# A change to a kernel

A Trainium2 kernel in raw Bass. Each change is traced through the code before it is run; then its result is given, and at the end why.

## The inputs

The reference program's inputs, by name, type and shape:

~~~text
L0_attn_x: float32 [4, 2048, 256]
L0_attn_sin: float32 [1369, 16]
L0_attn_cos: float32 [1369, 16]
L0_attn_w_qkv: float32 [256, 768]
L0_attn_b_qkv: float32 [768]
L0_attn_w_proj: float32 [256, 256]
L0_attn_b_proj: float32 [256]
L0_ffn_w_gate: float32 [704, 256]
L0_ffn_w_up: float32 [704, 256]
L0_ffn_w_down: float32 [256, 704]
~~~

## The kernel

This version passes the check below. Parts that the changes do not touch are left out, as marked.

~~~python
from contextlib import ExitStack
import concourse.bass as bass
from concourse import mybir
F32 = mybir.dt.float32
BF16 = mybir.dt.bfloat16
I32 = mybir.dt.int32
ALU = mybir.AluOpType
ACT = mybir.ActivationFunctionType
AX = mybir.AxisListType
P = 128
B, N, C = 4, 2048, 256
H, DH = 16, 16
HALF = DH // 2
G = B * H
ROPE = 1369
PRE = N - ROPE
FF = 704
FH = FF // 2
BLK = 16
CT = C // P
CHUNK = 512
CHUNKS = N // CHUNK
NCH = B * CHUNKS
KT = N // P
TILES = B * KT
SCALE = 0.25
EPS = 1e-5
PARTS = 3
STACK = 6 * DH
ROWS = STACK + PARTS
UNROLL = 4
FK = [(0, 128), (128, 128), (256, FH - 256)]
BELOW = 1.0 + 2.0 ** -22
# ... lines 34 to 41 stand in the diff
    def __init__(self, eng, i):
        self.eng, self.i, self.products = eng, i, {}
    def __mul__(self, k):
        if k not in self.products:
            self.products[k] = self.eng.snap(self.i * k)
        return self.products[k]
class At:
    def __init__(self, i, c):
        self.i, self.c, self.u = i, c, c % UNROLL
    def times(self, k, plus=0):
        return self.i * (UNROLL * k) + (self.c * k + plus)
    def back(self, steps):
        return At(self.i, self.c - steps)
    def static(self, c):
        return isinstance(self.i, int) and self.c == c
    def quad(self, k, plus=0):
        return self.i * k + (self.c // UNROLL * k + plus)
def wait_after(eng, sem, value):
    if not isinstance(value, int) or value > 0:
        eng.wait_ge(sem, value)
def run_steps(eng, total, stages):
    longest = max(lag for lag, _ in stages)
    first = -(-(longest + UNROLL) // UNROLL) * UNROLL
    last = total // UNROLL * UNROLL
    def straight(s):
        for lag, fn in stages:
            if 0 <= s - lag < total:
                fn(At(0, s - lag))
    if last - first < UNROLL:
        first = last = total + longest
    for s in range(first):
        straight(s)
    if last > first:
        with eng.Fori(0, (last - first) // UNROLL) as register:
            i = Turn(eng, register)
            for u in range(UNROLL):
                for lag, fn in stages:
# ... lines 79 to 91 stand in the diff
    with ctx:
        def sb(name, shape, dt=F32):
            return ctx.enter_context(nc.sbuf_tensor(name, shape, dt))
# ... lines 95 to 101 stand in the diff
        v_all = sb("v_all", [P, B * H * KT * DH])
        wgT = sb("wgT", [P, CT, FF])
        wuT = sb("wuT", [P, CT, FF])
        wdT = sb("wdT", [P, 6, C])
        wp = sb("wp", [P, CT, C])
        bp_bc = sb("bp_bc", [P, C])
# ... lines 108 to 111 left out
        def carve():
            at = [0]
            def take(words, pattern=None, dt=F32, **dims):
                a = arena[:, at[0]:at[0] + words]
                at[0] += words
                assert at[0] <= arena_words
                if dt != F32:
                    a = a.bitcast(dt)
                return a.rearrange(pattern, **dims) if pattern else a
            return take
        take = carve()
# ... lines 123 to 131 left out
        bqk = take(4)
        bv_bc = take(C)
        WB = (6 * C + 6 * C + 2 * FF) // BLK
        take = carve()
        w_nat = take(WB * BLK)
        w_xn = take(WB * BLK)
        w_m = take(WB * BLK)
        w_am, w_sc, w_inv = take(WB), take(WB), take(WB)
        take = carve()
        qs = [take(N // 2, dt=BF16) for _ in range(4)]
        ks = [take(N // 2, dt=BF16) for _ in range(4)]
        pt = [take(N) for _ in range(2)]
        vs = [take(KT * 32, "p (t d) -> p t d", t=KT) for _ in range(2)]
        ost = [take(CHUNK) for _ in range(2)]
        mx = [take(KT * CHUNKS, "p (q c) -> p q c", c=CHUNKS) for _ in range(2)]
# ... lines 147 to 153 stand in the diff
        y_r = [take(C) for _ in range(4)]
        x1_r = [take(C) for _ in range(4)]
        xh_r = [take(C) for _ in range(4)]
        xm_r = [take(C) for _ in range(2)]
        xhT_r = [take(C, "p (c t) -> p c t", c=CT) for _ in range(2)]
        y2_r = [take(C) for _ in range(4)]
# ... lines 160 to 163 left out
        sum1, sum2, var1, var2 = (take(4) for _ in range(4))
        x_am, x_sc, x_inv = ([take(C // BLK) for _ in range(2)] for _ in range(3))
        h_am, h_sc, h_inv = ([take(FF // BLK) for _ in range(2)] for _ in range(3))
        hh_r = [v_all[:, i * FF:(i + 1) * FF] for i in range(4)]
        hm_r = [v_all[:, (4 + i) * FF:(5 + i) * FF] for i in range(2)]
        e_r = [v_all[:, (6 + i) * FF:(7 + i) * FF] for i in range(2)]
# ... lines 170 to 178 stand in the diff
        qk_psum, qk_out, v_psum, v_out = (sem(n) for n in ("qk_psum", "qk_out", "v_psum", "v_out"))
        rot_ready, rotsin, t1_done, qr_done, p1_done, r1_done, p2_done, parts_ready = (sem(n) for n in (
# ... lines 181 to 192 stand in the diff
        y2_done, y2_step, std2_done, ln2_step, o_done = (sem(n) for n in ("y2_done", "y2_step", "std2_done", "ln2_step", "o_done"))
        wg_n = w_nat[:, 0:6 * C].rearrange("p (r c) -> p r c", c=C)
        wu_n = w_nat[:, 6 * C:12 * C].rearrange("p (r c) -> p r c", c=C)
        wd_n = w_nat[:, 12 * C:].rearrange("p (r f) -> p r f", f=FF)
        LEFT = FF - 5 * P
        block = ctx.enter_context(nc.Block())
        @block.sync
        def _(sp):
            for dst, src in ((wg_n, w_gate), (wu_n, w_up)):
                sp.dma_start(dst[:, 0:5, :], src[0:5 * P, :].rearrange("(r p) c -> p r c", p=P)).then_inc(wffn_in, 16)
# ... lines 203 to 216 left out
            def load_x(n):
                wait_after(sp, v_psum, n.times(2, -2))
                sp.dma_start(xt[n.u % 2], xT.rearrange("(c p) t -> p c t", p=P)[:, :, bass.ds(n.times(CHUNK), CHUNK)]
                             ).then_inc(xt_in[n.u % 2], 16)
            def store_parts(n):
                sp.wait_ge(parts_ready, n.times(1, 1))
                for j in range(PARTS):
                    dst = qk_dram[n.quad(1)].rearrange("m j s h d t -> j (s h d) m t")
                    sp.dma_start(dst[j, :, :, n.u * CHUNK:(n.u + 1) * CHUNK], part[n.u % 2][:, j]
                                 ).then_inc(parts_out[n.u % 2], 16)
# ... lines 227 to 260 stand in the diff
            with sp.Fori(1, B) as b:
                with sp.Fori(0, KT // 4) as q:
                    for c in range(4):
                        load_tile(b, q, c)
        @block.tensor
        def _(pe):
# ... lines 267 to 269 left out
            for nat in (wg_n, wu_n):
                for ct in range(CT):
                    for r0, nr in ((0, 4), (4, 2)):
                        wait_after(pe, wt_out, n - 3)
                        for r in range(r0, r0 + nr):
                            rows = min(P, FF - r * P)
                            mm = nc.tensor.transpose(ps[:, n % 4, (r - r0) * P:(r - r0) * P + rows],
# ... lines 277 to 289 left out
            def project(n):
                p = n.u % 2
                pe.wait_ge(xt_in[p], n.quad(32, 16 * (n.u // 2 + 1)))
                for m in range(4):
                    wait_after(pe, qk_out, n.times(4, m - 3))
                    for c in range(CT):
                        mm = nc.tensor.matmul(ps[:, m, :], wqk[:, c, m * P:(m + 1) * P], xt[p][:, c],
                                              start=(c == 0), stop=(c == CT - 1))
                    mm.then_inc(qk_psum, 1)
                for v in range(2):
                    wait_after(pe, v_out, n.times(2, v - 1))
                    for t in range(2):
                        for c in range(CT):
                            mm = nc.tensor.matmul(ps[:, 4 + v, t * C:(t + 1) * C],
                                                  xt[p][:, c, (2 * v + t) * P:(2 * v + t + 1) * P], wv[:, c],
                                                  start=(c == 0), stop=(c == CT - 1))
                    mm.then_inc(v_psum, 1)
            run_steps(pe, NCH, [(0, project)])
            pe.wait_ge(b_const, 2)
# ... lines 309 to 327 stand in the diff
            def t_tile(g, kb, qb):
# ... lines 329 to 375 stand in the diff
            pe.wait_ge(s_done, G * TILES_S)
            def proj(n):
                pe.wait_ge(att_n, n.times(1, 1))
                wait_after(pe, y_done, n.times(1))
                for ct in range(CT):
                    mm = nc.tensor.matmul(ps[:, 0, 0:C], at_r[n.u][:, ct], wp[:, ct], start=(ct == 0), stop=(ct == CT - 1))
                mm.then_inc(proj_psum, 1)
            def xT_tile(n):
                pe.wait_ge(xh_done, n.times(1, 1))
                wait_after(pe, hT_out, n.times(2, -4))
                for ct in range(CT):
                    mm = nc.tensor.transpose(ps[:, 1, ct * P:(ct + 1) * P], xh_r[n.u][:, ct * P:(ct + 1) * P], ident[:, :])
                mm.then_inc(xhT_psum, 1)
            def gate_up(n):
                pe.wait_ge(xhT_out, n.times(1, 1))
                for hf in range(2):
                    wait_after(pe, h_done, n.times(2, hf - 1))
                    for ct in range(CT):
                        for w, bank in ((wgT, 2 + 2 * hf), (wuT, 3 + 2 * hf)):
                            mm = nc.tensor.matmul(ps[:, bank, 0:FH], xhT_r[n.u % 2][:, ct], w[:, ct, hf * FH:(hf + 1) * FH],
# ... lines 396 to 417 left out
        def _(act):
# ... lines 419 to 425 left out
            for hf in range(2):
                for r in range(CT):
# ... lines 428 to 431 left out
                    nc.scalar.activation(wdT[0:nf, 3 * hf + 2, r * P:(r + 1) * P], ps[0:nf, n % 4, 2 * P:3 * P],
                                         ACT.Copy).then_inc(wt_out, 1)
                    n += 1
            act.wait_ge(wa_in, 64)
            act.wait_ge(prep, 4)
            act.wait_ge(wt_out, 12)
            def qk_out_of_psum(n):
                p = n.u % 2
                wait_after(act, t1_done, n.times(1, -1))
# ... lines 441 to 447 stand in the diff
                    nc.scalar.activation(rot[p][a:a + 64], q_f[p][b:b + 64], ACT.Copy).then_inc(rot_ready, 1)
            run_steps(act, NCH, [(0, qk_out_of_psum)])
# ... lines 450 to 495 stand in the diff
                nc.scalar.activation(x1_r[n.u], y_r[n.u], ACT.Identity, bias=shift1[:, n.u:n.u + 1],
                                     scale=rstd1[:, n.u:n.u + 1]).then_inc(x1_done, 1)
            def norm2(n):
                act.wait_ge(ln2_step, n.quad(LN_STEPS, LN_STEPS))
                wait_after(act, out_st[n.u], n.quad(16))
                nc.scalar.activation(o_r[n.u], y2_r[n.u], ACT.Identity, bias=shift2[:, n.u:n.u + 1],
                                     scale=rstd2[:, n.u:n.u + 1]).then_inc(o_done, 1)
# ... lines 503 to 505 left out
            def xT_out(n):
                act.wait_ge(xhT_psum, n.times(1, 1))
                wait_after(act, gu_psum, n.times(2, -2))
                nc.scalar.activation(xhT_r[n.u % 2], ps[:, 1, 0:C].rearrange("p (c t) -> p c t", c=CT),
                                     ACT.Copy).then_inc(xhT_out, 1)
            def hT_out_of_psum(n):
                wait_after(act, dn_psum, n.times(1, -1))
                for hf, bank in enumerate((6, 1)):
                    act.wait_ge(hT_psum, n.times(2, hf + 1))
                    nf = FK[2][1]
                    nc.scalar.activation(hT_r[n.u % 2][:, 3 * hf:3 * hf + 2], ps[:, bank, 0:2 * P]
# ... lines 517 to 560 stand in the diff
            nc.vector.tensor_tensor(w_nat.rearrange("p (b e) -> p b e", e=BLK), w_xn.rearrange("p (b e) -> p b e", e=BLK),
                                    w_sc.unsqueeze(2).broadcast_to([P, WB, BLK]), ALU.mult).then_inc(w_quant, 1)
            nc.vector.memset(cos_t[:, 0:PRE], 1.0).then_inc(prep, 1)
            nc.vector.memset(sin_t[:, 0:PRE], 0.0).then_inc(prep, 1)
# ... lines 565 to 571 stand in the diff
            def times_cos(n):
                p = n.u % 2
                dve.wait_ge(qk_out, n.times(4, 4))
                wait_after(dve, parts_ready, n.times(1, -1))
                nc.vector.tensor_tensor(rop[p], q_f[p], cos_t[:, n.u * CHUNK:(n.u + 1) * CHUNK].unsqueeze(1)
                                        .broadcast_to([P, 4, CHUNK]), ALU.mult).then_inc(t1_done, 1)
# ... lines 578 to 591 left out
            def v_out_of_psum(n):
                for v in range(2):
# ... lines 594 to 596 left out
                    dst = v_all[:, bass.ds(base, H * KT * DH)].rearrange("p (h t d) -> p t h d", h=H, t=KT)
                    nc.vector.tensor_tensor(dst[:, k0:k0 + 2], ps[:, 4 + v, :].rearrange("p (t h d) -> p t h d", t=2, h=H),
                                            bv_bc.rearrange("p (h d) -> p h d", h=H).unsqueeze(1)
                                            .broadcast_to([P, 2, H, DH]), ALU.add).then_inc(v_out, 1)
            run_steps(dve, NCH, [(2, other_parts), (0, times_cos), (0, v_out_of_psum), (1, rope_and_first_part)])
            def maxima(g):
# ... lines 603 to 622 stand in the diff
                if n.u != 3:
                    return
                at = lambda k: n.quad(VAR_STEPS, k)
                dve.wait_ge(in_bn, n.times(1, 1))
                nc.vector.tensor_tensor(ln_d, bn[:, :, 1], bn[:, :, 4], ALU.subtract).then_inc(step, 1)
                nc.vector.tensor_tensor(var, bn[:, :, 2], bn[:, :, 5], ALU.add).then_inc(step, 1)
                nc.vector.tensor_tensor(sums, bn[:, :, 1], bn[:, :, 4], ALU.add).then_inc(step, 1)
                dve.wait_ge(step, at(3))
                nc.vector.tensor_tensor(ln_d, ln_d, ln_d, ALU.mult).then_inc(step, 1)
# ... lines 632 to 635 left out
            def inverse_std(n, sums, var, sd, r, shift, done, step, used):
                if n.u != 3:
                    return
                at = lambda k: n.quad(LN_STEPS, k)
                def link(k, ins):
                    ins.then_inc(step, 1)
                    dve.wait_ge(step, at(k))
                dve.wait_ge(done, n.quad(1, 1))
                wait_after(dve, used, n.times(1, -3))
                link(1, nc.vector.reciprocal(sd, sd))
                link(2, nc.vector.tensor_tensor(ln_t, sd, sd, ALU.mult))
                link(3, nc.vector.tensor_tensor(ln_t, ln_t, var, ALU.mult))
                link(4, nc.vector.tensor_scalar(ln_t, ln_t, -0.5, 1.5, ALU.mult, ALU.add))
# ... lines 649 to 657 stand in the diff
                wait_after(dve, x1_done, n.times(1, -3))
                nc.vector.tensor_tensor(y_r[n.u], ps[:, 0, 0:C], xr_r[n.u], ALU.add).then_inc(y_done, 1)
                dve.wait_ge(y_done, n.times(1, 1))
                nc.vector.bn_stats(bn1[:, n.u], y_r[n.u]).then_inc(y_step, 1)
                variance(n, bn1, sum1, var1, y_step, var1_step)
            def residual2(n):
                dve.wait_ge(dn_psum, n.times(1, 1))
                wait_after(dve, o_done, n.times(1, -3))
                nc.vector.tensor_tensor(y2_r[n.u], ps[:, 7, 0:C], x1_r[n.u], ALU.add).then_inc(y2_done, 1)
# ... lines 667 to 703 stand in the diff
            nc.gpsimd.memset(wu_n[LEFT:P, 5, :], 0.0).then_inc(w_pad, 1)
            pool.wait_ge(prep, 4)
            def times_sin(n):
                p = n.u % 2
                pool.wait_ge(rot_ready, n.times(2, 2))
                nc.gpsimd.tensor_tensor(rot[p], rot[p], sin_t[:, n.u * CHUNK:(n.u + 1) * CHUNK].unsqueeze(1)
                                        .broadcast_to([P, 4, CHUNK]), ALU.mult).then_inc(rotsin, 1)
# ... lines 711 to 718 left out
            for s in range(4):
                mm = nc.gpsimd.memset(ks[s][96:99, :], 1.0)
# ... lines 721 to 723 left out
            for p in range(2):
                nc.gpsimd.memset(vs[p][:, :, DH + 1:], 0.0)
                mm = nc.gpsimd.memset(vs[p][:, :, DH:DH + 1], 1.0)
# ... lines 727 to 732 left out
            def split_maxima(g):
                for r in range(CHUNKS):
                    at = lambda k: g.times(3 * CHUNKS, 3 * r + k)
                    p, q = g.u % 2, slice(4 * r, 4 * r + 4)
                    pool.wait_ge(neg_max, g.times(CHUNKS, r + 1))
                    nc.gpsimd.tensor_tensor(mp[p][:, q, 0], nm[p][:, q], ones[:, :], ALU.mult).then_inc(m_step, 1)
                    pool.wait_ge(m_step, at(1))
                    nc.gpsimd.tensor_tensor(res[p][:, q], nm[p][:, q], mp[p][:, q, 0], ALU.subtract).then_inc(m_step, 1)
                    pool.wait_ge(m_step, at(2))
                    nc.gpsimd.tensor_tensor(mp[p][:, q, 1], res[p][:, q], ones[:, :], ALU.mult).then_inc(m_step, 1)
                    pool.wait_ge(m_step, at(3))
# ... lines 744 to 760 stand in the diff
                v = t.rearrange("p (b e) -> p b e", e=BLK)
                nc.gpsimd.tensor_tensor(t, t, m, ALU.subtract).then_inc(step, 1)
                pool.wait_ge(step, at)
                nc.gpsimd.tensor_tensor(v, v, sc.unsqueeze(2).broadcast_to([P, blocks, BLK]), ALU.mult).then_inc(done, 1)
            def round_x(n):
                pool.wait_ge(xq_step, n.times(8, 8))
                rounded(xh_r[n.u], xm_r[n.u % 2], x_sc[n.u % 2], xr_step, n.times(1, 1), xh_done, C // BLK)
            def round_h(n):
# ... lines 769 to 775 stand in the diff
def kernel(**inputs):
    import numpy as np
    import concourse.bacc as bacc
    from concourse.bass_utils import run_bass_kernel_spmd
    a = {k.removeprefix("L0_"): np.asarray(v) for k, v in inputs.items()}
# ... lines 781 to 787 stand in the diff
        "sinT": a["attn_sin"].T,
        "cosT": a["attn_cos"].T,
        "w_qk": halves_first(w[:, 0:2 * C]),
        "w_v": w[:, 2 * C:],
        "b_qk": halves_first(b[None, 0:2 * C]).reshape(4, P).T,
        "b_v": b[2 * C:],
# ... lines 794 to 808 left out
~~~

## The check

Each version is built for the chip and then run in the instruction-level simulator with its race detector on. The run must end, and the outputs must be finite and agree with the reference within bounds. A version can fail by a data race, a semaphore race, a deadlock, NaN or inf, wrong values, a read of memory that it has not written, or a refusal by the build. The simulator fills memory that was never written with NaN and refuses most reads of bytes that still belong to an earlier tile.

## Change 1, to the kernel above

~~~diff
--- before.py
+++ after.py
@@ -34,8 +34,15 @@
 ROUND = 1.5 * 2.0 ** 22
 EXPONENT = 0x7F800000
 TILES_S = KT * CHUNKS
-S_BANKS, T_BANKS = 3, 3
-M_AFTER = (5, 9, 13)
+S_BANKS, T_BANKS, O_BANK = 4, 3, 7
+AHEAD = 4
+RING = []
+for _i in range(TILES_S):
+    RING.append(("s", _i, 0))
+    if _i == AHEAD - 1:
+        RING.append(("m", CHUNKS - 1, -1))
+    elif _i % 16 == AHEAD - 1:
+        RING.append(("m", _i // 16 - 1, 0))
 VAR_STEPS = 6
 LN_STEPS = 6
 class Turn:
@@ -79,13 +86,25 @@
                     fn(At(i, first + u - lag))
         for s in range(last, total + longest):
             straight(s)
-def bank_of(i, banks):
-    return i % banks if i < TILES_S - 1 else 1
-def before_in_bank(i, banks):
+def ring_place(kind, i):
+    return next(q for q, (k, j, _) in enumerate(RING) if (k, j) == (kind, i))
+def t_bank(i):
+    return S_BANKS + (i % T_BANKS if i < TILES_S - 1 else 1)
+def before_in_bank(i):
     d = 1
-    while bank_of((i - d) % TILES_S, banks) != bank_of(i, banks):
+    while t_bank((i - d) % TILES_S) != t_bank(i):
         d += 1
     return d
+def each_head(eng, first, fn):
+    turns = (G - first) // UNROLL
+    for g in range(first):
+        fn(At(0, g))
+    with eng.Fori(0, turns) as register:
+        i = Turn(eng, register)
+        for j in range(UNROLL):
+            fn(At(i, first + j))
+    for g in range(first + turns * UNROLL, G):
+        fn(At(0, g))
 def layer_kernel(nc, x, xT, sinT, cosT, w_qk, w_v, b_qk, b_v, w_proj, b_proj, w_gate, w_up, w_down, eye, out):
     nc.disable_value_cache = True
     ctx = ExitStack()
@@ -95,7 +114,9 @@
         def sem(name):
             return ctx.enter_context(nc.semaphore(name))
         qk_dram = nc.dram_tensor("qk_parts", (B, 4, PARTS, 2, 8, HALF, N), BF16, kind="Internal").ap()
+        qk_heads = qk_dram.rearrange("b (m k) j s h d t -> (b m) k j s h d t", k=2)
         att_dram = nc.dram_tensor("att", (G, DH + 1, N), F32, kind="Internal").ap()
+        inv_dram = nc.dram_tensor("inverse_sums", (G, N), F32, kind="Internal").ap()
         ps = ctx.enter_context(nc.psum_tensor("ps", [P, 8, 512], F32))
         ident = sb("ident", [P, P])
         ident16 = sb("ident16", [P, P], BF16)
@@ -147,7 +168,7 @@
         nm = [take(KT) for _ in range(2)]
         res = [take(KT) for _ in range(2)]
         mp = [take(KT * 2, "p (q j) -> p q j", dt=BF16, q=KT) for _ in range(2)]
-        take = carve()
+        sum_t = [take(KT) for _ in range(4)]
         at_r = [take(CT * P, "p (c t) -> p c t", c=CT) for _ in range(4)]
         sm_r = [take(CT * P, "p (c t) -> p c t", c=CT) for _ in range(4)]
         xr_r = [take(C) for _ in range(4)]
@@ -170,9 +191,11 @@
         ident_in, wffn_in, wa_in, tab_in, wp_in = (sem(n) for n in ("ident_in", "wffn_in", "wa_in", "tab_in", "wp_in"))
         xt_in = [sem(f"xt_in{i}") for i in range(2)]
         slot_in = [sem(f"slot_in{i}") for i in range(4)]
+        sum_in = [sem(f"sum_in{i}") for i in range(4)]
         c_in = [sem(f"c_in{i}") for i in range(4)]
         parts_out = [sem(f"parts_out{i}") for i in range(2)]
         o_store = [sem(f"o_store{i}") for i in range(2)]
+        inv_out = [sem(f"inv_out{i}") for i in range(4)]
         out_st = [sem(f"out_st{i}") for i in range(4)]
         w_pad, filled, w_step, w_quant, prep = (sem(n) for n in ("w_pad", "filled", "w_step", "w_quant", "prep"))
         wt_psum, wt_out, b_const = sem("wt_psum"), sem("wt_out"), sem("b_const")
@@ -181,12 +204,12 @@
             "rot_ready", "rotsin", "t1_done", "qr_done", "p1_done", "r1_done", "p2_done", "parts_ready"))
         s_psum, s_done, neg_max, m_step, m_split = (sem(n) for n in ("s_psum", "s_done", "neg_max", "m_step", "m_split"))
         mt_psum, mt_out, t_psum, p_ready = (sem(n) for n in ("mt_psum", "mt_out", "t_psum", "p_ready"))
-        pv_step, v_staged, o_out = (sem(n) for n in ("pv_step", "v_staged", "o_out"))
-        recip, att_n, xb_done, proj_psum, y_done, y_step = (sem(n) for n in (
-            "recip", "att_n", "xb_done", "proj_psum", "y_done", "y_step"))
+        pv_step, v_staged, o_out, inverted = (sem(n) for n in ("pv_step", "v_staged", "o_out", "inverted"))
+        att_n, xb_done, proj_psum, y_done, y_step = (sem(n) for n in (
+            "att_n", "xb_done", "proj_psum", "y_done", "y_step"))
         std1_done, ln1_step, x1_done = sem("std1_done"), sem("ln1_step"), sem("x1_done")
         xq_step, xr_step, xh_done, xhT_psum, xhT_out = (sem(n) for n in ("xq_step", "xr_step", "xh_done", "xhT_psum", "xhT_out"))
-        gu_psum, e_done, e1_done, si_step, h_done = (sem(n) for n in ("gu_psum", "e_done", "e1_done", "si_step", "h_done"))
+        gu_psum, e_done, h_done = (sem(n) for n in ("gu_psum", "e_done", "h_done"))
         hq_step, hr_step, hq_done, hT_psum, hT_out, dn_psum = (sem(n) for n in (
             "hq_step", "hr_step", "hq_done", "hT_psum", "hT_out", "dn_psum"))
         var1_step, var2_step = sem("var1_step"), sem("var2_step")
@@ -227,34 +250,63 @@
             run_steps(sp, NCH, [(0, load_x), (3, store_parts)])
             for p in range(2):
                 sp.wait_ge(parts_out[p], 16 * PARTS * NCH // 2)
-            def load_stacks(b, m, wait_from=0):
-                for h8 in range(8):
-                    slot = h8 % 4
-                    if h8 >= wait_from:
-                        sp.wait_ge(t_psum, b * (H * TILES_S) + (8 * m + h8 - 3) * TILES_S)
-                    for i, j in enumerate((0, 0, 0, 1, 1, 2)):
-                        sp.dma_start(qs[slot][DH * i:DH * i + DH, :], qk_dram[b, m, j, :, h8]).then_inc(slot_in[slot], 16)
-                    for i, n in ((0, 3), (3, 2), (5, 1)):
-                        sp.dma_start(ks[slot][DH * i:DH * i + DH * n, :], qk_dram[b, 2 + m, 0:n, :, h8]
-                                     ).then_inc(slot_in[slot], 16)
-            load_stacks(0, 0, wait_from=4)
-            load_stacks(0, 1)
-            with sp.Fori(1, B) as b:
-                load_stacks(b, 0)
-                load_stacks(b, 1)
-            for p in range(2):
-                sp.wait_ge(o_store[p], 16 * CHUNKS * (G // 2 + 1))
+            def load_stack(bm, h8):
+                slot = h8 % 4
+                for i, j in enumerate((0, 0, 0, 1, 1, 2)):
+                    sp.dma_start(qs[slot][DH * i:DH * i + DH, :], qk_heads[bm, 0, j, :, h8]).then_inc(slot_in[slot], 16)
+                for i, n in ((0, 3), (3, 2), (5, 1)):
+                    sp.dma_start(ks[slot][DH * i:DH * i + DH * n, :], qk_heads[bm, 1, 0:n, :, h8]
+                                 ).then_inc(slot_in[slot], 16)
+            def head(bm, c):
+                g = bm * 8 + c if isinstance(bm, int) else G // 2
+                g1, g2, g3, bm4 = (k if isinstance(bm, int) else sp.snap(k) for k in (
+                    bm * 8 + (c - 1), bm * 8 + (c - 2), bm * 8 + (c - 3), bm + (c + 4) // 8))
+                if 1 <= g <= G:
+                    sp.wait_ge(o_out, bm * 8 + c)
+                    for qb in range(CHUNKS):
+                        sp.dma_start(att_dram[g1, :, qb * CHUNK:(qb + 1) * CHUNK],
+                                     ost[(c - 1) % 2][32 * qb:32 * qb + DH + 1, :]).then_inc(o_store[(c - 1) % 2], 16)
+                if 2 <= g <= G + 1:
+                    sp.wait_ge(o_store[c % 2], bm * (64 * CHUNKS) + 16 * CHUNKS * ((c - 2) // 2 + 2))
+                    if g >= 6:
+                        sp.wait_ge(inv_out[(c - 2) % 4], bm * 32 + 16 * ((c - 6) // 4 + 1))
+                    sp.dma_start(sum_t[(c - 2) % 4], att_dram[g2, DH, :].rearrange("(p t) -> p t", p=P)
+                                 ).then_inc(sum_in[(c - 2) % 4], 16)
+                if g >= 3:
+                    sp.wait_ge(inverted, bm * 8 + (c - 2))
+                    sp.dma_start(inv_dram[g3].rearrange("(p t) -> p t", p=P), sum_t[(c - 3) % 4]
+                                 ).then_inc(inv_out[(c - 3) % 4], 16)
+                if g < G - 4:
+                    sp.wait_ge(t_psum, bm * (8 * TILES_S) + (c + 1) * TILES_S)
+                    load_stack(bm4, (c + 4) % 8)
+            for h8 in range(4):
+                load_stack(0, h8)
+            for c in range(8):
+                head(0, c)
+            with sp.Fori(1, G // 8 - 1) as bm:
+                for c in range(8):
+                    head(bm, c)
+            for c in range(8):
+                head(G // 8 - 1, c)
             att_v = att_dram.rearrange("(b g) r t -> b g r t", b=B)
+            inv_v = inv_dram.rearrange("(b g) t -> b g t", b=B)
             def load_tile(b, q, c):
                 if not isinstance(q, int):
                     sp.wait_ge(y_done, b * KT + q * 4 + (c - 3))
                 for ct in range(CT):
-                    src = att_v[b, ct * 8:ct * 8 + 8, :, bass.ds(q * (4 * P) + c * P, P)]
-                    sp.dma_start(at_r[c][:, ct], src[:, 0:DH]).then_inc(c_in[c], 16)
-                    sp.dma_start(sm_r[c][:, ct], src[:, DH:DH + 1].broadcast_to([8, DH, P])).then_inc(c_in[c], 16)
+                    heads, tokens = slice(ct * 8, ct * 8 + 8), bass.ds(q * (4 * P) + c * P, P)
+                    sp.dma_start(at_r[c][:, ct], att_v[b, heads, 0:DH, tokens]).then_inc(c_in[c], 16)
+                    sp.dma_start(sm_r[c][:, ct], inv_v[b, heads, tokens].unsqueeze(1).broadcast_to([8, DH, P])
+                                 ).then_inc(c_in[c], 16)
                 sp.dma_start(xr_r[c], x[bass.ds(b * N + q * (4 * P) + c * P, P), :]).then_inc(c_in[c], 16)
             for c in range(4):
                 load_tile(0, 0, c)
+            for c in range(3):
+                head(G // 8, c)
+            for p in range(2):
+                sp.wait_ge(o_store[p], 16 * CHUNKS * (G // 2 + 1))
+            for p in range(4):
+                sp.wait_ge(inv_out[p], 16 * G // 4)
             with sp.Fori(1, KT // 4) as q:
                 for c in range(4):
                     load_tile(0, q, c)
@@ -309,19 +361,32 @@
             pe.wait_ge(prep, 5)
             pe.wait_ge(qk_out, 4 * NCH)
             pe.wait_ge(v_out, 2 * NCH)
+            def ring_free(g, q):
+                back = q - S_BANKS
+                if g.static(0) and back >= 0 and RING[back][2] < 0:
+                    back -= S_BANKS
+                if g.static(0) and back < 0:
+                    return
+                kind, i, head_off = RING[back]
+                h = g.back((1 if back < 0 else 0) - head_off)
+                if kind == "s":
+                    pe.wait_ge(s_done, h.times(TILES_S, i + 1))
+                else:
+                    pe.wait_ge(mt_out, h.times(CHUNKS, i + 1))
             def s_tile(g, i):
                 if i == 0:
                     pe.wait_ge(slot_in[g.u], g.quad(144, 144))
-                wait_after(pe, s_done, g.times(TILES_S, i - before_in_bank(i, S_BANKS) + 1))
+                q = ring_place("s", i)
+                ring_free(g, q)
                 qt, kc = i // CHUNKS, i % CHUNKS
-                nc.tensor.matmul(ps[:, bank_of(i, S_BANKS), :], qs[g.u][0:STACK, qt * P:(qt + 1) * P],
+                nc.tensor.matmul(ps[:, q % S_BANKS, :], qs[g.u][0:STACK, qt * P:(qt + 1) * P],
                                  ks[g.u][0:STACK, kc * CHUNK:(kc + 1) * CHUNK],
                                  start=True, stop=True).then_inc(s_psum, 1)
             def m_tile(g, r):
                 pe.wait_ge(m_split, g.times(CHUNKS, r + 1))
-                wait_after(pe, mt_out, g.times(CHUNKS, r))
-                wait_after(pe, o_out, g.times(1, -1))
-                bank = ps[96:99, 6 + g.u % 2, :].bitcast(BF16)
+                q = ring_place("m", r)
+                ring_free(g.back(RING[q][2]), q)
+                bank = ps[96:99, q % S_BANKS, :].bitcast(BF16)
                 for t in range(4):
                     mm = nc.tensor.transpose(bank[:, t * P:(t + 1) * P], mp[g.u % 2][:, 4 * r + t, 0:PARTS], ident16[:, :])
                 mm.then_inc(mt_psum, 1)
@@ -329,47 +394,45 @@
                 i = kb * CHUNKS + qb
                 if kb == 0:
                     pe.wait_ge(mt_out, g.times(CHUNKS, qb + 1))
-                wait_after(pe, p_ready, g.times(TILES_S, i - before_in_bank(i, T_BANKS) + 1))
-                nc.tensor.matmul(ps[:, S_BANKS + bank_of(i, T_BANKS), :], ks[g.u][0:ROWS, kb * P:(kb + 1) * P],
+                wait_after(pe, p_ready, g.times(TILES_S, i - before_in_bank(i) + 1))
+                nc.tensor.matmul(ps[:, t_bank(i), :], ks[g.u][0:ROWS, kb * P:(kb + 1) * P],
                                  qs[g.u][0:ROWS, qb * CHUNK:(qb + 1) * CHUNK],
                                  start=True, stop=True).then_inc(t_psum, 1)
             def pv(g, kb):
                 if kb == 0:
                     pe.wait_ge(v_staged, g.times(1, 1))
+                    wait_after(pe, o_out, g.times(1))
                 pe.wait_ge(p_ready, g.times(TILES_S, CHUNKS * (kb + 1)))
                 for qb in range(CHUNKS):
-                    mm = nc.tensor.matmul(ps[32 * qb:32 * qb + 32, 6 + g.u % 2, :], vs[g.u % 2][:, kb, :],
+                    mm = nc.tensor.matmul(ps[32 * qb:32 * qb + 32, O_BANK, :], vs[g.u % 2][:, kb, :],
                                           pt[kb % 2][:, qb * CHUNK:(qb + 1) * CHUNK],
                                           start=(kb == 0), stop=(kb == KT - 1))
                 mm.then_inc(pv_step, 1)
             def head(g):
-                nxt, made, last = g.back(-1), 0, g.static(G - 1)
+                nxt, after = g.back(-1), g.back(-2)
                 for kb in range(KT):
-                    due = 0 if last else min(TILES_S, (kb + 1) * TILES_S // (KT - 1))
                     for qb in range(CHUNKS):
                         t_tile(g, kb, qb)
-                        for _ in range((due - made) // (CHUNKS - qb)):
-                            s_tile(nxt, made)
-                            made += 1
-                    if kb in M_AFTER and not last:
-                        m_tile(nxt, M_AFTER.index(kb))
+                        i = kb * CHUNKS + qb + AHEAD
+                        if i < TILES_S and not g.static(G - 1):
+                            s_tile(nxt, i)
+                        elif i >= TILES_S and not g.static(G - 1) and not g.static(G - 2):
+                            s_tile(after, i - TILES_S)
+                    if kb % 4 == 3 and not g.static(G - 1):
+                        m_tile(nxt, kb // 4)
                     if kb:
                         pv(g, kb - 1)
                     elif not g.static(0):
                         pv(g.back(1), KT - 1)
-                if not last:
-                    m_tile(nxt, CHUNKS - 1)
-            for i in range(TILES_S):
-                s_tile(At(0, 0), i)
-            for r in range(CHUNKS):
-                m_tile(At(0, 0), r)
-            head(At(0, 0))
-            with pe.Fori(0, G // 4 - 1) as register:
-                i = Turn(pe, register)
-                for j in range(4):
-                    head(At(i, 1 + j))
-            for g in range(G - 3, G):
-                head(At(0, g))
+            for kind, i, head_off in RING:
+                if kind == "s":
+                    s_tile(At(0, 0), i)
+                elif not head_off:
+                    m_tile(At(0, 0), i)
+            for i in range(AHEAD):
+                s_tile(At(0, 1), i)
+            m_tile(At(0, 0), CHUNKS - 1)
+            each_head(pe, 1, head)
             pv(At(0, G - 1), KT - 1)
             pe.wait_ge(wp_in, 32)
             pe.wait_ge(o_out, G)
@@ -441,7 +504,7 @@
                 for m in range(4):
                     act.wait_ge(qk_psum, n.times(4, m + 1))
                     nc.scalar.activation(q_f[p][:, m], ps[:, m, :], ACT.Identity, bias=bqk[:, m:m + 1],
-                                         scale=SCALE if m < 2 else 1.0).then_inc(qk_out, 1)
+                                         scale=1.0 if m % 2 else SCALE).then_inc(qk_out, 1)
                 act.wait_ge(qk_out, n.times(4, 4))
                 wait_after(act, qr_done, n.times(1, -1))
                 for a, b in ((0, 64), (64, 0)):
@@ -450,46 +513,30 @@
             act.sem_inc(o_store[0], 16 * CHUNKS)
             act.sem_inc(o_store[1], 16 * CHUNKS)
             def maxima(g, r):
+                bank = ring_place("m", r) % S_BANKS
                 act.wait_ge(mt_psum, g.times(CHUNKS, r + 1))
                 nc.scalar.activation(qs[g.u][96:99, r * CHUNK:(r + 1) * CHUNK],
-                                     ps[96:99, 6 + g.u % 2, :].bitcast(BF16)[:, 0:CHUNK], ACT.Copy).then_inc(mt_out, 1)
+                                     ps[96:99, bank, :].bitcast(BF16)[:, 0:CHUNK], ACT.Copy).then_inc(mt_out, 1)
             def out_of_psum(g):
                 act.wait_ge(pv_step, g.times(KT, KT))
                 act.wait_ge(o_store[g.u % 2], g.quad(32 * CHUNKS, 16 * CHUNKS * (g.u // 2 + 1)))
-                nc.scalar.activation(ost[g.u % 2], ps[:, 6 + g.u % 2, :], ACT.Copy).then_inc(o_out, 1)
-            def store(g):
-                act.wait_ge(o_out, g.times(1, 1))
-                for qb in range(CHUNKS):
-                    act.dma_start(att_dram[g.times(1), :, qb * CHUNK:(qb + 1) * CHUNK],
-                                  ost[g.u % 2][32 * qb:32 * qb + DH + 1, :]).then_inc(o_store[g.u % 2], 16)
+                nc.scalar.activation(ost[g.u % 2], ps[:, O_BANK, :], ACT.Copy).then_inc(o_out, 1)
             def head(g):
-                nxt, last = g.back(-1), g.static(G - 1)
                 for kb in range(KT):
                     wait_after(act, pv_step, g.times(KT, kb - 1))
                     for qb in range(CHUNKS):
                         i = kb * CHUNKS + qb
                         act.wait_ge(t_psum, g.times(TILES_S, i + 1))
                         nc.scalar.activation(pt[kb % 2][:, qb * CHUNK:(qb + 1) * CHUNK],
-                                             ps[:, S_BANKS + bank_of(i, T_BANKS), :], ACT.Exp).then_inc(p_ready, 1)
+                                             ps[:, t_bank(i), :], ACT.Exp).then_inc(p_ready, 1)
                         if not g.static(0) and kb == 1 and qb == 0:
                             out_of_psum(g.back(1))
-                    if not g.static(0) and kb == 1:
-                        store(g.back(1))
-                    if kb in M_AFTER and not last:
-                        maxima(nxt, M_AFTER.index(kb))
-                if not last:
-                    maxima(nxt, CHUNKS - 1)
+                    if kb % 4 == 3 and not g.static(G - 1):
+                        maxima(g.back(-1), kb // 4)
             for r in range(CHUNKS):
                 maxima(At(0, 0), r)
-            head(At(0, 0))
-            with act.Fori(0, G // 4 - 1) as register:
-                i = Turn(act, register)
-                for j in range(4):
-                    head(At(i, 1 + j))
-            for g in range(G - 3, G):
-                head(At(0, g))
+            each_head(act, 1, head)
             out_of_psum(At(0, G - 1))
-            store(At(0, G - 1))
             def norm1(n):
                 act.wait_ge(ln1_step, n.quad(LN_STEPS, LN_STEPS))
                 wait_after(act, y2_done, n.times(1, -3))
@@ -517,44 +564,53 @@
                                          .rearrange("p (k t) -> p k t", k=2), ACT.Copy)
                     nc.scalar.activation(hT_r[n.u % 2][0:nf, 3 * hf + 2], ps[0:nf, bank, 2 * P:3 * P],
                                          ACT.Copy).then_inc(hT_out, 1)
-            def one_plus_exp(n):
+            def silu(n):
+                wait_after(act, h_done, n.times(2, -2))
                 for hf in range(2):
-                    e = e_r[n.u % 2][:, hf * FH:(hf + 1) * FH]
                     act.wait_ge(gu_psum, n.times(2, hf + 1))
-                    nc.scalar.activation(e, ps[:, 2 + 2 * hf, 0:FH], ACT.Exp, scale=-1.0).then_inc(e_done, 1)
-                    act.wait_ge(e_done, n.times(2, hf + 1))
-                    nc.scalar.activation(e, e, ACT.Identity, bias=1.0).then_inc(e1_done, 1)
+                    nc.scalar.activation(e_r[n.u % 2][:, hf * FH:(hf + 1) * FH], ps[:, 2 + 2 * hf, 0:FH], ACT.Silu
+                                         ).then_inc(e_done, 1)
             def std(n, step, var, sd, done):
                 if n.u == 3:
                     act.wait_ge(step, n.quad(VAR_STEPS, VAR_STEPS))
                     nc.scalar.activation(sd, var, ACT.Sqrt).then_inc(done, 1)
             run_steps(act, TILES, [
-                (14, norm2), (6, norm1), (7, xT_out), (9, hT_out_of_psum), (7, one_plus_exp),
+                (14, norm2), (6, norm1), (7, xT_out), (9, hT_out_of_psum), (7, silu),
                 (2, lambda n: std(n, var1_step, var1, std1, std1_done)),
                 (10, lambda n: std(n, var2_step, var2, std2, std2_done)), (14, store_out)])
             for c in range(4):
                 act.wait_ge(out_st[c], 16 * TILES // 4)
         @block.vector
         def _(dve):
-            def quantise(x, xn, m, am, sc, inv, step, at, blocks):
-                def link(k, ins):
-                    ins.then_inc(step, 1)
-                    dve.wait_ge(step, at(k))
+            def quantise(jobs):
                 def v(a):
                     return a.rearrange("p (b e) -> p b e", e=BLK)
-                def bc(a):
+                def bc(a, blocks):
                     return a.unsqueeze(2).broadcast_to([P, blocks, BLK])
-                link(1, nc.vector.tensor_reduce(am, v(x), AX.X, ALU.max, apply_absolute_value=True))
-                nc.vector.tensor_scalar(sc, am, 1.0 / 6.0, 1e-12, ALU.mult, ALU.max).then_inc(step, 1)
-                link(3, nc.vector.tensor_scalar(inv, am, BELOW / 6.0, 1e-12 * BELOW, ALU.mult, ALU.max))
-                link(4, nc.vector.reciprocal(inv, inv))
-                link(5, nc.vector.tensor_tensor(v(xn), v(x), bc(inv), ALU.mult))
-                link(6, nc.vector.tensor_scalar(m.bitcast(I32), xn.bitcast(I32), EXPONENT, None, ALU.bitwise_and))
-                link(7, nc.vector.tensor_scalar(m, m, 1.0, ROUND, ALU.max, ALU.mult))
-                return nc.vector.tensor_tensor(xn, xn, m, ALU.add)
+                for k in range(1, 9):
+                    for x, xn, m, am, sc, inv, step, at, blocks in jobs:
+                        if k > 1:
+                            dve.wait_ge(step, at({3: 1, 4: 2}.get(k, k - 1)))
+                        if k == 1:
+                            ins = nc.vector.tensor_reduce(am, v(x), AX.X, ALU.max, apply_absolute_value=True)
+                        elif k == 2:
+                            ins = nc.vector.tensor_scalar(inv, am, BELOW / 6.0, 1e-12 * BELOW, ALU.mult, ALU.max)
+                        elif k == 3:
+                            ins = nc.vector.tensor_scalar(sc, am, 1.0 / 6.0, 1e-12, ALU.mult, ALU.max)
+                        elif k == 4:
+                            ins = nc.vector.reciprocal(inv, inv)
+                        elif k == 5:
+                            ins = nc.vector.tensor_tensor(v(xn), v(x), bc(inv, blocks), ALU.mult)
+                        elif k == 6:
+                            ins = nc.vector.tensor_scalar(m.bitcast(I32), xn.bitcast(I32), EXPONENT, None, ALU.bitwise_and)
+                        elif k == 7:
+                            ins = nc.vector.tensor_scalar(m, m, 1.0, ROUND, ALU.max, ALU.mult)
+                        else:
+                            ins = nc.vector.tensor_tensor(xn, xn, m, ALU.add)
+                        ins.then_inc(step, 1)
             dve.wait_ge(w_pad, 1)
             dve.wait_ge(wffn_in, 80)
-            quantise(w_nat, w_xn, w_m, w_am, w_sc, w_inv, w_step, lambda k: k, WB).then_inc(w_step, 1)
+            quantise([(w_nat, w_xn, w_m, w_am, w_sc, w_inv, w_step, lambda k: k, WB)])
             dve.wait_ge(w_step, 8)
             nc.vector.tensor_tensor(w_xn, w_xn, w_m, ALU.subtract).then_inc(w_quant, 1)
             dve.wait_ge(w_quant, 1)
@@ -565,7 +621,7 @@
             dve.wait_ge(tab_in, 64)
             nc.vector.tensor_scalar(sin_t[0:64, PRE:N], sin_t[0:64, PRE:N], -1.0, None, ALU.mult).then_inc(prep, 1)
             dve.wait_ge(wa_in, 64)
-            nc.vector.tensor_scalar(bqk[:, 0:2], bqk[:, 0:2], SCALE, None, ALU.mult).then_inc(prep, 1)
+            nc.vector.tensor_scalar(bqk[:, 0:4:2], bqk[:, 0:4:2], SCALE, None, ALU.mult).then_inc(prep, 1)
             dve.wait_ge(ident_in, 16)
             nc.vector.tensor_copy(ident16[:, :], ident[:, :]).then_inc(prep, 1)
             dve.wait_ge(prep, 5)
@@ -603,20 +659,21 @@
                 for i in range(TILES_S):
                     qt, kc = i // CHUNKS, i % CHUNKS
                     dve.wait_ge(s_psum, g.times(TILES_S, i + 1))
-                    nc.vector.tensor_reduce(mx[g.u % 2][:, qt, kc:kc + 1], ps[:, bank_of(i, S_BANKS), :], AX.X,
+                    nc.vector.tensor_reduce(mx[g.u % 2][:, qt, kc:kc + 1], ps[:, ring_place("s", i) % S_BANKS, :], AX.X,
                                             ALU.max).then_inc(s_done, 1)
                     if i % 16 == 15:
                         dve.wait_ge(s_done, g.times(TILES_S, i + 1))
                         r = i // 16
                         nc.vector.tensor_reduce(nm[g.u % 2][:, 4 * r:4 * r + 4], mx[g.u % 2][:, 4 * r:4 * r + 4], AX.X,
                                                 ALU.max, negate=True).then_inc(neg_max, 1)
-            maxima(At(0, 0))
-            with dve.Fori(0, G // 4 - 1) as register:
-                i = Turn(dve, register)
-                for j in range(4):
-                    maxima(At(i, 1 + j))
+                    if i == 47 and not (isinstance(g.i, int) and g.c < 3):
+                        invert_sums(g.back(3))
+            def invert_sums(g):
+                dve.wait_ge(sum_in[g.u], g.quad(16, 16))
+                nc.vector.reciprocal(sum_t[g.u], sum_t[g.u]).then_inc(inverted, 1)
+            each_head(dve, 3, maxima)
             for g in range(G - 3, G):
-                maxima(At(0, g))
+                invert_sums(At(0, g))
             dve.wait_ge(pv_step, G * KT)
             dve.wait_ge(o_out, G)
             def variance(n, bn, sums, var, in_bn, step):
@@ -649,9 +706,6 @@
                 link(5, nc.vector.tensor_tensor(r, sd, ln_t, ALU.mult))
                 nc.vector.scalar_tensor_tensor(out=shift, in0=sums, scalar=-0.5, in1=r,
                                                op0=ALU.mult, op1=ALU.mult).then_inc(step, 1)
-            def sum_inverse(n):
-                dve.wait_ge(c_in[n.u], n.quad(80, 80))
-                nc.vector.reciprocal(sm_r[n.u], sm_r[n.u]).then_inc(recip, 1)
             def residual1(n):
                 dve.wait_ge(proj_psum, n.times(1, 1))
                 dve.wait_ge(xb_done, n.times(1, 1))
@@ -667,37 +721,33 @@
                 dve.wait_ge(y2_done, n.times(1, 1))
                 nc.vector.bn_stats(bn2[:, n.u], y2_r[n.u]).then_inc(y2_step, 1)
                 variance(n, bn2, sum2, var2, y2_step, var2_step)
-            def quantise_x(n):
+            def job_x(n):
                 p = n.u % 2
                 dve.wait_ge(x1_done, n.times(1, 1))
                 wait_after(dve, xhT_psum, n.times(1, -3))
                 wait_after(dve, xh_done, n.times(1, -1))
-                quantise(x1_r[n.u], xh_r[n.u], xm_r[p], x_am[p], x_sc[p], x_inv[p], xq_step,
-                         lambda k: n.times(8, k), C // BLK).then_inc(xq_step, 1)
-            def quantise_h(n):
+                return (x1_r[n.u], xh_r[n.u], xm_r[p], x_am[p], x_sc[p], x_inv[p], xq_step, lambda k: n.times(8, k), C // BLK)
+            def job_h(n):
                 p = n.u % 2
-                nb = FH // BLK
                 wait_after(dve, hq_done, n.times(2, -2))
-                for hf in range(2):
-                    cols, blks = slice(hf * FH, (hf + 1) * FH), slice(hf * nb, (hf + 1) * nb)
-                    dve.wait_ge(h_done, n.times(2, hf + 1))
-                    quantise(hh_r[n.u][:, cols], hh_r[n.u][:, cols], hm_r[p][:, cols], h_am[p][:, blks], h_sc[p][:, blks],
-                             h_inv[p][:, blks], hq_step, lambda k: n.times(16, 8 * hf + k), nb).then_inc(hq_step, 1)
+                dve.wait_ge(h_done, n.times(2, 2))
+                return (hh_r[n.u], hh_r[n.u], hm_r[p], h_am[p], h_sc[p], h_inv[p], hq_step, lambda k: n.times(8, k), FF // BLK)
+            def quantise_xh(n):
+                quantise([job_x(n)] + ([job_h(n.back(2))] if n.c >= 2 else []))
+            def quantise_last_h(n):
+                if n.static(TILES - 2) or n.static(TILES - 1):
+                    quantise([job_h(n)])
             def silu_up(n):
                 wait_after(dve, hT_psum, n.times(2, -6))
                 for hf in range(2):
                     cols = slice(hf * FH, (hf + 1) * FH)
-                    e, h = e_r[n.u % 2][:, cols], hh_r[n.u][:, cols]
-                    dve.wait_ge(e1_done, n.times(2, hf + 1))
-                    nc.vector.reciprocal(e, e).then_inc(si_step, 1)
-                    dve.wait_ge(si_step, n.times(4, 2 * hf + 1))
-                    nc.vector.tensor_tensor(h, ps[:, 2 + 2 * hf, 0:FH], e, ALU.mult).then_inc(si_step, 1)
-                    dve.wait_ge(si_step, n.times(4, 2 * hf + 2))
-                    nc.vector.tensor_tensor(h, ps[:, 3 + 2 * hf, 0:FH], h, ALU.mult).then_inc(h_done, 1)
+                    dve.wait_ge(e_done, n.times(2, hf + 1))
+                    nc.vector.tensor_tensor(hh_r[n.u][:, cols], ps[:, 3 + 2 * hf, 0:FH], e_r[n.u % 2][:, cols],
+                                            ALU.mult).then_inc(h_done, 1)
             run_steps(dve, TILES, [
                 (3, lambda n: inverse_std(n, sum1, var1, std1, rstd1, shift1, std1_done, ln1_step, x1_done)),
                 (11, lambda n: inverse_std(n, sum2, var2, std2, rstd2, shift2, std2_done, ln2_step, o_done)),
-                (10, residual2), (2, residual1), (1, sum_inverse), (6, quantise_x), (8, quantise_h), (7, silu_up)])
+                (10, residual2), (2, residual1), (6, quantise_xh), (8, quantise_last_h), (7, silu_up)])
         @block.gpsimd
         def _(pool):
             nc.gpsimd.memset(wg_n[LEFT:P, 5, :], 0.0)
@@ -744,17 +794,11 @@
                     nc.gpsimd.tensor_tensor(mp[p][:, q, 2], res[p][:, q], mp[p][:, q, 1], ALU.subtract).then_inc(m_split, 1)
                     if r == 0:
                         stage_v(g)
-            split_maxima(At(0, 0))
-            with pool.Fori(0, G // 4 - 1) as register:
-                i = Turn(pool, register)
-                for j in range(4):
-                    split_maxima(At(i, 1 + j))
-            for g in range(G - 3, G):
-                split_maxima(At(0, g))
+            each_head(pool, 1, split_maxima)
             pool.wait_ge(wp_in, 32)
             pool.wait_ge(pv_step, G * KT)
             def normalise(n):
-                pool.wait_ge(recip, n.times(1, 1))
+                pool.wait_ge(c_in[n.u], n.quad(80, 80))
                 nc.gpsimd.tensor_tensor(at_r[n.u], at_r[n.u], sm_r[n.u], ALU.mult).then_inc(att_n, 1)
                 nc.gpsimd.tensor_tensor(xr_r[n.u], xr_r[n.u], bp_bc[:, :], ALU.add).then_inc(xb_done, 1)
             def rounded(t, m, sc, step, at, done, blocks):
@@ -769,7 +813,7 @@
                 p, nb = n.u % 2, FH // BLK
                 for hf in range(2):
                     cols = slice(hf * FH, (hf + 1) * FH)
-                    pool.wait_ge(hq_step, n.times(16, 8 * hf + 8))
+                    pool.wait_ge(hq_step, n.times(8, 8))
                     rounded(hh_r[n.u][:, cols], hm_r[p][:, cols], h_sc[p][:, hf * nb:(hf + 1) * nb], hr_step,
                             n.times(2, hf + 1), hq_done, nb)
             run_steps(pool, TILES, [(1, normalise), (6, round_x), (8, round_h)])
@@ -781,7 +825,7 @@
     x, w, b = a["attn_x"], a["attn_w_qkv"], a["attn_b_qkv"]
     def halves_first(t):
         rows = t.shape[0]
-        return t.reshape(rows, 4, 8, 2, HALF).transpose(0, 1, 3, 2, 4).reshape(rows, 2 * C)
+        return t.reshape(rows, 2, 2, 8, 2, HALF).transpose(0, 2, 1, 4, 3, 5).reshape(rows, 2 * C)
     arrays = {
         "x": x.reshape(B * N, C),
         "xT": x.reshape(B * N, C).T,
~~~

### Trace

**Step 1. Inventory.**
- Constants: four S banks, three T banks, `O_BANK` 7, and `RING`, which interleaves score tiles with maxima transposes.
- Helpers: `ring_place`, `t_bank`, `before_in_bank`, `each_head`.
- Names: `qk_heads`, `inv_dram`, `sum_t`; semaphores `sum_in`, `inv_out`, `inverted`; removed are `recip`, `si_step`, `e1_done`. One `carve()` goes, so `at_r` onward follows the attention buffers.
- Sync: `load_stack`, `head`, `load_tile`; it stores `ost`, loads sums, stores inverses.
- Tensor: `ring_free`, `s_tile`, `m_tile`, `pv` and the loop over heads.
- Scalar: the maxima copy reads a ring bank, stores move to sync, exp plus reciprocal becomes Silu.
- Vector: `quantise` takes interleaved jobs, `bqk` is scaled at columns 0 and 2, `invert_sums` is added.
- GpSimd: `normalise` waits on `c_in`; `round_h` waits for 8 per tile.
- Host: the head order is regrouped.

**Step 2. Ring contents.** `RING` gets `("s", i, 0)` for 64 tiles. After s3 comes `("m", 3, -1)`, and after s19, s35 and s51 come m0, m1 and m2. The length is 68, a multiple of 4, so banks repeat identically in each head. Places: s0..s3 at 0..3, m3 of the previous head at 4, s4 at 5, m0 at 21.

**Step 3. Does the PE issue in ring order?** `i = kb * CHUNKS + qb + AHEAD` gives s4..s63 of `nxt`, then s0..s3 of `after`. At kb=3 the last tile is i=19, then `m_tile(nxt, 0)`; at kb=7, s35 then m1; at kb=11, s51 then m2; at kb=15, s0..s3 of `after`, then `m_tile(nxt, 3)`. That is ring order. The prologue emits head 0's entries without m3, then s0..s3 of head 1, then `m_tile(At(0, 0), 3)`. It agrees.

**Step 4. `ring_free`, first trips.** Head 0, s0..s3: `back` is negative and `g.static(0)` returns. Head 0, s7 is at place 8: `back` is 4, whose head_off is -1, so `back` becomes 0 and the wait is s_done >= 1. Correct, as place 4 is unused there. Head 0, m3: `g.back(-1)` is head 1, q=4, back=0, so s_done >= 65. Head 1's s0 was issued just before, so this is met. Head 1, s7: back=4, kind "m", h = head 0, mt_out >= 4, correct.

**Step 5. Middle trip.** In the PE loop for head 30, m3 of head 31 calls `ring_free` for head 32 and waits for s_done >= 32·64+1. Head 32's s0 was issued as `after` at kb=15, and the vector engine reduces it after finishing head 31. Met.

**Step 6. Last trips.** `each_head(pe, 1, head)` has (64−1)//4 = 15 turns: head 0, heads 1..60 in the loop, then 61, 62, 63 straight. Head 61 has `after` = 63, which exists, and its m3 is for head 62 with the wait 63·64+1 = 4033, which head 63's s0 supplies.

Head 62 is `At(0, 62)`, with `nxt` = 63 and `after` = 64. The lines `elif i >= TILES_S and not g.static(G - 1) and not g.static(G - 2)` skip s0..s3 of head 64, correctly, as there is no such head. But `if kb % 4 == 3 and not g.static(G - 1): m_tile(nxt, kb // 4)` still runs at kb=15 with r=3.

What does that transpose wait for? In `m_tile(At(0, 63), 3)`, q = 4 and `RING[q][2]` = -1, so the call is `ring_free(At(0, 64), 4)`. There `back` = 0. `g.static(0)` is false, as c is 64, so neither special case applies. `RING[0]` is `("s", 0, 0)` and `h = g.back(0)` is head 64. The wait is `pe.wait_ge(s_done, h.times(TILES_S, i + 1))` = 64·64 + 1 = 4097.

**Step 7. Can s_done reach 4097?** The printed increment is in the vector engine's `maxima`, one per tile. `each_head(dve, 3, maxima)` covers heads 0..2, 3..62 and 63, so 64 heads × 64 = 4096. The later `pe.wait_ge(s_done, G * TILES_S)` names the same total of 4096. No other printed line increments it, and a 4097th would need an s tile of head 64, which the PE never issues. The wait is one short forever.

**Step 8. Consequence.** The PE stops in head 62 before `pv(62, 14)`. The scalar engine, in head 62 at kb=15, then waits in `maxima(At(0, 63), 3)` on mt_psum >= 256, the transpose that never issues. The vector engine finishes its maxima and waits in `invert_sums` for sums of late heads. Sync waits on o_out. Nothing frees the PE.

**Step 9. Could something fail earlier?**
- O bank: `pv(g, 0)` waits for o_out >= g. The scalar engine copies head g−1 out after exp tile kb=1, qb=0, whose t tile the PE issues before that `pv`. No cycle and no overlap on bank 7.
- T banks 3..5: tile i waits for the p_ready of the tile before it in its bank; `t_bank(63)` is 4, and `before_in_bank` uses the same function.
- Ring banks 0..3: the next writer waits for s_done or mt_out of the previous occupant, so the PE never writes beside a reader there. The PSUM page of the Trainium skill makes bank × quadrant the unit to guard, and these waits guard the whole bank.
- `o_store`: sync at c=2 waits for 128, the initial 64 plus head 0's four DMAs of 16; head 2's store is issued later. The full count is awaited, as the Trainium skill's DMA page requires.
- `sum_t`: the load of head 6's slot waits for `inv_out[0]` >= 16·((8−6... corrected next.

**Step 10. Correction and remainder.** For sync step g=6 (bm=0, c=6) the slot is (6−2)%4 = 0, reused from head 0, and the wait is 16·(0+1) = 16. That is head 0's inverse store, so it closes. `inverted` >= g−2 covers heads up to g−3 before each inverse store. The vector engine's `invert_sums(g−3)` at tile 47 of head g needs sync step g−1, which needs o_out >= g−1. That is met at kb=1 of PE head g−1, while tile 47 is issued at kb=10. No cycle.
- Quantise: am is k=1, inv k=2, sc k=3, reciprocal waits for 2, and the product waits for 4. Ordered.
- `bqk` columns 0 and 2 match `1.0 if m % 2 else SCALE` and the host's regrouping.
- `arena_words` is left out, so the arena assertion cannot be checked.

**Step 11. Weighing.** No earlier fault shows in the printed lines. The wait for 4097 is certain on every schedule, because it is an arithmetic excess over all increments. The forecast is that the run stops making progress at the end of head 62, with PE, scalar, vector and sync all waiting.

Verdict before the run: it deadlocks (chance of passing: 3 in 100).

### Result

The version deadlocked.

~~~text
DeadlockException: Deadlock detected!
simulate(): machine quiescent with 33 timeline(s) still parked — deadlock:
  core 0 I-11870: parked on SemWait { wait: SyncWait { sync_type: semaphore, id: 156, ant_name: Some("mt_psum"), wait_mode: sem_ge_imm, wait_value: Some(256), wait_reg: None }, receive_overhead_ns: 8 }
  core 0 I-15515: parked on SemWait { wait: SyncWait { sync_type: semaphore, id: 112, ant_name: Some("sum_in1"), wait_mode: sem_ge_imm, wait_value: Some(256), wait_reg: None }, receive_overhead_ns: 7 }
  core 0 I-17955: parked on SemWait { wait: SyncWait { sync_type: semaphore, id: 160, ant_name: Some("pv_step"), wait_mode: sem_ge_imm, wait_value: Some(1024), wait_reg: None }, receive_overhead_ns: 8 }
  core 0 I-1832: parked on SemWait { wait: SyncWait { sync_type: semaphore, id: 162, ant_name: Some("o_out"), wait_mode: sem_ge_imm, wait_value: Some(63), wait_reg: None }, receive_overhead_ns: 0 }
  core 0 I-7935: parked on SemWait { wait: SyncWait { sync_type: semaphore, id: 152, ant_name: Some("s_done"), wait_mode: sem_ge_imm, wait_value: Some(4097), wait_reg: None }, receive_overhead_ns: 29 }
[cut]
~~~

## Trying a fix

Steps 6 and 7 found this fault: `s_done` >= 4097 is the parked `ring_free(At(0, 64), 4)`, and `mt_psum` >= 256 is its missing transpose. A repair must name bank 0's real previous occupant, head 63's s60. The message is cut.

~~~diff
--- before.py
+++ after.py
@@ -364,4 +364,6 @@
             def ring_free(g, q):
                 back = q - S_BANKS
+                if g.static(G):
+                    back -= S_BANKS
                 if g.static(0) and back >= 0 and RING[back][2] < 0:
                     back -= S_BANKS
~~~

For `At(0, 64)` and q = 4, `back` becomes -4. `RING[-4]` is place 64, s60, and `h` is head 63, so the wait is 63·64+61 = 4093, which the 4096 increments reach. Loop heads hold a register, so `static(G)` leaves them alone. No buffer or increment count changes. The tail counts of `o_store`, `sum_in` and `inv_out` close; what remains is a hidden fault in the merged arena or the left-out lines. Chance of passing: 82 in 100.

The patched version passed the check.

The run confirms that the first message is gone and the outputs pass; the patched version was not run on a chip. The patch cures the fault: the last transpose waits for s60, bank 0's actual previous occupant, and no overlap or part of the change is given up. The try's statement that a repair must name that occupant is too strict: `m_tile` could instead skip `ring_free` for head 64, since its `m_split` wait already follows that reduction through `neg_max`. That variant was not run.

## Why change 1 failed

A wait for a bank's previous occupant must name an instruction that the program issues. When `s_tile(after, ...)` is skipped for head 64, the predecessor of the last ring entry has to be skipped in the wait too. Before the change `m_tile` used banks 6 and 7 and waited on `m_split`, `mt_out` and `o_out`, never on a following head's scores. The rule comes from the code's arithmetic. A chip would hang too (not run): the Trainium skill's page on debugging hangs lists unsatisfiable semaphore waits as a cause.

The trace in hindsight. The forecast was right. Step 6 decided it by following the last transpose into head 64, and step 7 closed it by counting the increments. Step 8's waits of the scalar engine, the vector engine and sync match the message; GpSimd's wait on `pv_step` was not listed there.

Step 9 is false in its T banks: it puts them at 3..5 and `t_bank(63)` at 4. `t_bank` adds `S_BANKS`, which is now 4, so they are banks 4..6 and 5; as printed in the trace they would overlap ring bank 3. The forecast does not rest on this. The unfinished `sum_t` item of step 9 also names head 6, where sync step 6 loads head 4 into slot 0; step 10 mends this.

Step 10 left the arena assertion open because `arena_words` is not printed; reaching the simulator shows that the build accepted it. The failing run stopped before the layer's tail. The patched version ran through it and passed, which bears out step 10's quantise and scaling checks and showed no second fault.

To carry over. When a software-pipelined ring books an entry under the next iteration, compute its wait for the last iteration: a predecessor that is skipped there leaves the count short.
